# A change to a kernel

A Trainium2 kernel in raw Bass. Each change is traced through the code before it is run; then its result is given, and at the end why.

## The inputs

From the reference program:

~~~python
kernel_name = 'mk_macaron_d1_jaxref_r8_658e68'
_drawn_inputs = setup_inputs
def setup_inputs(seed: int=0):
    np.random.seed(seed)
    _w = jnp.asarray
    def _L0_attn_setup():
        import jax, jax.numpy as jnp
        import numpy as np
        D_MODEL = 128
        N_HEADS = 16
        HEAD_DIM = D_MODEL // N_HEADS
        SCALE = HEAD_DIM ** (-0.5)
        def apply_rotary(x):
            seq_len = x.shape[-2]
            freqs = 10000.0 ** (jnp.arange(0, HEAD_DIM, 2.0, dtype=jnp.float32) / HEAD_DIM)
            t = jnp.arange(seq_len, dtype=jnp.float32)
            angles = t[:, None] * freqs[None, :]
            sin = jnp.sin(angles)[None, None]
            cos = jnp.cos(angles)[None, None]
            x1, x2 = (x[..., ::2], x[..., 1::2])
            return jnp.concatenate([x1 * cos - x2 * sin, x2 * cos + x1 * sin], axis=-1)
        key = jax.random.key(seed)
        ks = jax.random.split(key, 5)
        B, T = (2, 256)
        std = D_MODEL ** (-0.5)
        return {'x': jax.random.normal(ks[0], (B, T, D_MODEL), dtype=jnp.float32), 'qkv_w': jax.random.normal(ks[1], (D_MODEL, 3 * D_MODEL), dtype=jnp.float32) * std, 'qkv_b': jnp.zeros((3 * D_MODEL,), dtype=jnp.float32), 'out_w': jax.random.normal(ks[2], (D_MODEL, D_MODEL), dtype=jnp.float32) * std, 'out_b': jnp.zeros((D_MODEL,), dtype=jnp.float32)}
    _L0_attn_in = _L0_attn_setup()
    def _L0_ffn_setup():
        import jax, jax.numpy as jnp
        import numpy as np
        B, T, C = (4, 256, 128)
        E, F, K = (8, 256, 2)
        key = jax.random.key(seed)
        k0, k1, k2, k3 = jax.random.split(key, 4)
        s = lambda d: 1.0 / np.sqrt(d)
        x = jax.random.normal(k0, (B, T, C), dtype=jnp.float32)
        Wr = jax.random.normal(k1, (E, C), dtype=jnp.float32) * s(C)
        W1 = jax.random.normal(k2, (E, 2 * F, C), dtype=jnp.float32) * s(C)
        W2 = jax.random.normal(k3, (E, C, F), dtype=jnp.float32) * s(F)
        return {'x': x, 'Wr': Wr, 'W1': W1, 'W2': W2}
    _L0_ffn_in = _L0_ffn_setup()
    _d = {'L0_attn_x': _L0_attn_in['x'], 'L0_attn_qkv_w': _L0_attn_in['qkv_w'], 'L0_attn_qkv_b': _L0_attn_in['qkv_b'], 'L0_attn_out_w': _L0_attn_in['out_w'], 'L0_attn_out_b': _L0_attn_in['out_b'], 'L0_ffn_Wr': _L0_ffn_in['Wr'], 'L0_ffn_W1': _L0_ffn_in['W1'], 'L0_ffn_W2': _L0_ffn_in['W2']}
    _x0 = _d['L0_attn_x']
    _d['L0_attn_x'] = jax.random.normal(jax.random.fold_in(jax.random.key(seed), 1), (4, 1024, 128), dtype=_x0.dtype)
    del _x0
    return _d
def setup_inputs(seed=0):
    import zlib
    import numpy as np
    out = dict(_drawn_inputs(seed))
    spreads = {'L0_attn_qkv_b': (0.0, 0.1), 'L0_attn_out_b': (0.0, 0.1)}
    factors = {}
    for name, (base, spread) in spreads.items():
        noise = np.random.default_rng([zlib.crc32(name.encode()), seed]).standard_normal(out[name].shape)
        drawn = base * np.exp(spread * noise) if base else spread * noise
        out[name] = jnp.asarray(drawn.astype(out[name].dtype))
    for name, factor in factors.items():
        out[name] = (out[name] * factor).astype(out[name].dtype)
    return out
~~~

## The kernel

This version passes the check below. Parts that the changes do not touch are left out, as marked.

~~~python
from contextlib import ExitStack
import numpy as np
import concourse.bass as bass
from concourse import mybir
F32 = mybir.dt.float32
BF16 = mybir.dt.bfloat16
F16 = mybir.dt.float16
U32 = mybir.dt.uint32
I32 = mybir.dt.int32
ALU = mybir.AluOpType
ACT = mybir.ActivationFunctionType
AX_X = mybir.AxisListType.X
P = 128
B, T, D = 4, 1024, 128
H, HD = 16, 8
E, F = 8, 256
N = B * T
EPS = 1e-5
# ... lines 19 to 22 left out
SCALE = float(HD) ** -0.5
CH = 512
TPC = CH // P
NCH = N // CH
CPB = T // CH
NH = B * H
KB = T // P
# ... lines 30 to 32 left out
GROUPS = len(K_PARTS)
STACK = GROUPS * HD
STORED = 16 * GROUPS * 2
ROWS = STACK + PARTS
HALF = 64
QUARTERS = 4
QW = T // QUARTERS
VW = 32
PIECE = H * CH // P
QSLOTS = 4
LAG = 2
PSLOTS = 8
HALVES = 2 * KB
MT_AT = 10
OUT_AT = 6
COPY_AT = 3
# ... lines 49 to 58 stand in the diff
def at_least(eng, sem, count):
    if isinstance(count, int) and count <= 0:
        return
    eng.wait_ge(sem, count)
class Banks:
    def __init__(self):
        self.key, self.row, self.out = ([{} for _ in range(QSLOTS)] for _ in range(3))
        self.key_user, self.row_user, self.out_user = ([{} for _ in range(QSLOTS)] for _ in range(3))
        ring, out = list(SCORE_BANKS), OUT_BANK
        user = {}
        for n in range(2 * QSLOTS):
            u = n % QSLOTS
            for i in range(HALVES):
# ... lines 72 to 76 left out
                if i == MT_AT:
                    self.row_user[u] = self.back(user.get(ring[0]), n)
                    self.row[u] = ring[0]
                    user[ring[0]] = ("row", n, 0)
# ... lines 81 to 85 left out
            if u == QSLOTS - 1:
                assert tuple(ring) == SCORE_BANKS and out == OUT_BANK, (ring, out)
# ... lines 88 to 90 left out
BANKS = Banks()
class Order:
    def __init__(self, eng, sem):
        self.eng, self.sem, self.base, self.k = eng, sem, 0, 0
    def start(self, base):
        self.base, self.k = base, 0
    def mark(self, ins):
        self.k += 1
        ins.then_inc(self.sem, 1)
    def wait(self):
        self.eng.wait_ge(self.sem, self.base + self.k)
    def then(self, ins):
        self.mark(ins)
        self.wait()
def steps(eng, count, per, body):
    rounds = count // per
# ... lines 107 to 113 left out
def build(nc, x_in, qkv_w, qkv_b, v_b, out_w, out_b, wr_t, w1_in, w2_t, cos_t, sin_t, out):
    q_stack = nc.dram_tensor("q_stack", (NH, STACK, T), BF16).ap()
    k_stack = nc.dram_tensor("k_stack", (NH, STACK, T), BF16).ap()
    rdens = nc.dram_tensor("rdens", (NCH, 2, H, QW), F32).ap()
    o_parts = nc.dram_tensor("o_parts", (NH, P, QW), F32).ap()
    with ExitStack() as ctx:
        def sb(name, shape, dt=F32):
            return ctx.enter_context(nc.sbuf_tensor(name, shape, dt))
        def sem(name):
            return ctx.enter_context(nc.semaphore(name))
# ... lines 124 to 132 left out
        wqkv = sb("wqkv", [P, 3, D])
        bqk = sb("bqk", [P, 2])
        bv = sb("bv", [P, D])
# ... lines 136 to 141 left out
        blank = sb("blank", [P, CH], BF16)
        expert_id = sb("expert_id", [P, E])
        X = sb("X", [P, N // P, D])
        V = sb("V", [P, B, H, KB, HD])
        stats = sb("stats", [P, 2, TPC, 6])
        mv = sb("mv", [P, 2, TPC, 2])
        var = sb("var", [P, 2, TPC])
        half_var = sb("half_var", [P, 2, TPC])
        rstd = sb("rstd", [P, 2, TPC])
        tmp = sb("tmp", [P, 2, TPC])
# ... lines 152 to 155 left out
        x2n = sb("x2n", [P, TPC, D])
        x2T = sb("x2T", [P, CH])
# ... lines 158 to 172 left out
        raw = rest
        swapped = sb("swapped", [P, 2, CH])
        Q_all = sb("Q", [P, QSLOTS // 2, T], BF16)
        K_all = sb("K", [P, QSLOTS // 2, T], BF16)
        Q = [Q_all[u // 2 * HALF:(u // 2 + 1) * HALF, u % 2, :] for u in range(QSLOTS)]
# ... lines 178 to 181 left out
        vh = sb("vh", [P, 2, KB, VW])
        mx = sb("mx", [P, 2, KB])
        negm = sb("negm", [P, 2, KB])
        mparts = sb("mparts", [P, 2, PARTS, KB], BF16)
        mrow = sb("mrow", [PARTS * KB, 2, P], BF16)
# ... lines 187 to 192 left out
        ps = ctx.enter_context(nc.psum_tensor("ps", [P, 8, 512], F32))
        hid = [ps[:, 0, :], ps[:, 1, :], ps[:, 2, :], ps[:, 3, :]]
        ypsum = [ps[:, 4 + s, :].rearrange("p (t c) -> p t c", t=TPC) for s in range(2)]
        tpsum = ps[:, 6, :]
        qk_bank = [ps[:, 7, :], tpsum]
# ... lines 198 to 211 stand in the diff
        w2_loaded = [sem(f"w2_loaded{e}") for e in range(E)]
        router_loaded = sem("router_loaded")
        w_loaded = sem("w_loaded")
        x_loaded = [sem("x_loaded0"), sem("x_loaded1"), sem("x_loaded_rest")]
# ... lines 216 to 218 left out
        moments_order = sem("moments_order")
# ... lines 220 to 241 left out
        x2n_ready = sem("x2n_ready")
        x2T_in_psum = sem("x2T_in_psum")
        x2T_ready = sem("x2T_ready")
        qk_in_psum = sem("qk_in_psum")
        v_in_psum = sem("v_in_psum")
        v_ready = sem("v_ready")
# ... lines 248 to 253 stand in the diff
        lo_ready = sem("lo_ready")
        stored = [sem("q_stored"), sem("k_stored")]
        head_loaded = [sem(f"head_loaded{u}") for u in range(QSLOTS)]
        max_in_psum = sem("max_in_psum")
        max_read = sem("max_read")
# ... lines 259 to 282 left out
        def _(sp):
            def load_x(c0, c1, done):
                sp.dma_start(X[:, TPC * c0:TPC * c1, :],
# ... lines 286 to 301 left out
            for where, weight in ((wqkv[:], qkv_w), (bqk[:], qkv_b), (bv[:], v_b.to_broadcast((P, D))), (wo[:], out_w),
                                  (bo[:], out_b.to_broadcast((P, D))), (cos[:], cos_t), (sin[:], sin_t)):
                sp.dma_start(where, weight).then_inc(w_loaded, 16)
            def store_parts(r, u, only=(0, 1), halves=(0, 1)):
                for w, stack, which in ((0, q_stack, Q_PARTS), (1, k_stack, K_PARTS)):
# ... lines 307 to 309 left out
                    for g, i in enumerate(which):
                        for a in halves:
                            row = g * HD + a * HD // 2
                            dst = stack[bass.ds(r * H, H), row:row + HD // 2, u * CH:(u + 1) * CH]
                            sp.dma_start(dst, parts[a * HALF:(a + 1) * HALF, w, i, :]).then_inc(stored[w], 16)
            def load_head(r, u):
                n = QSLOTS * r + u
                at_least(sp, probs_used, KB * (n - QSLOTS + 1))
# ... lines 318 to 350 left out
            def load_den(r, u):
                c = CPB * r + u
                at_least(sp, den_inverted, c)
                for a in range(2):
                    src = o_parts[bass.ds(r * H, H), VW * (2 * u + a) + HD, :].rearrange("h (s q) -> h s q", q=PIECE)
                    sp.dma_start(den[a * HALF:(a + 1) * HALF, :], src).then_inc(den_loaded, 16)
            def load_att(r, u):
# ... lines 358 to 364 left out
                for a in range(2):
                    at = P // QUARTERS * (2 * u + a)
                    sp.dma_start(att[:, u, a * QW:(a + 1) * QW], o_parts[bass.ds(r * H, H), at:at + HD, :]).then_inc(att_loaded[u], 16)
# ... lines 368 to 389 left out
            def store_out(c):
                sp.wait_ge(acc_done, E * (NCH + c + 1))
                row = c * CH
                sp.dma_start(out[bass.ds(row, CH), :].rearrange("(t p) d -> p t d", p=P),
                             X[:, bass.ds(c * TPC, TPC), :]).then_inc(out_stored, 16)
# ... lines 395 to 411 left out
        def _(pool):
# ... lines 413 to 417 left out
            for e in range(E):
                seq.then(nc.gpsimd.memset(expert_id[:, e:e + 1], float(e)))
            nc.gpsimd.tensor_copy(identb[:], ident[:]).then_inc(consts_ready, 1)
            def qk_sum(c, w):
                z = 2 * c + w
                pool.wait_ge(rot_ready, z + 1)
                at_least(pool, mid_ready, z - 1)
                nc.gpsimd.tensor_tensor(qf[:, w, :], rot[:, w, 0, :], rot[:, w, 1, :], ALU.add).then_inc(rot_sum, 1)
            def qk_rest(c, w):
                z = 2 * c + w
                pool.wait_ge(rot_sum, z + 1)
                pool.wait_ge(hi_ready, z + 1)
                nc.gpsimd.tensor_tensor(rest[:, w, :], qf[:, w, :], parts[:, w, 0, :], ALU.subtract).then_inc(rest_ready, 1)
            def qk_lo(c, w):
# ... lines 432 to 434 left out
                nc.gpsimd.tensor_tensor(parts[:, w, 2, :], rest[:, w, :], parts[:, w, 1, :], ALU.subtract).then_inc(lo_ready, 1)
            def split(c):
                for w in range(2):
                    qk_sum(c, w)
                    qk_rest(c, w)
                    qk_lo(c, w)
            for u in range(CPB):
                split(u)
            seq.then(nc.gpsimd.memset(vh[:], 1.0))
            seq.then(nc.gpsimd.memset(K_all[32:HALF, :, :], 1.0))
            nc.gpsimd.memset(K_all[HALF + 32:P, :, :], 1.0).then_inc(stacks_ready, 1)
            pool.wait_ge(stacks_ready, 1)
            with pool.Fori(1, NCH // CPB - 1) as r:
                for u in range(CPB):
                    split(CPB * r + u)
# ... lines 450 to 452 left out
            def max_parts(r, u):
# ... lines 454 to 456 left out
                pool.wait_ge(max_read, KB * (n + 1))
                at_least(pool, mT_in_psum, n - 1)
                alone(pool)
                seq.then(nc.gpsimd.tensor_scalar(negm[:, 0, :], mx[:, s, :], -1.0, None, ALU.mult))
                alone(pool)
                seq.then(nc.gpsimd.tensor_copy(mparts[:, s, 0, :], negm[:, 0, :]))
                seq.then(nc.gpsimd.tensor_tensor(negm[:, 1, :], negm[:, 0, :], mparts[:, s, 0, :], ALU.subtract))
                alone(pool)
                seq.then(nc.gpsimd.tensor_copy(mparts[:, s, 1, :], negm[:, 1, :]))
                nc.gpsimd.tensor_tensor(mparts[:, s, 2, :], negm[:, 1, :], mparts[:, s, 1, :], ALU.subtract).then_inc(mparts_ready, 1)
            def v_head(r, u):
                n = QSLOTS * r + u
                at_least(pool, probs_used, KB * (n - 1))
                alone(pool)
                nc.gpsimd.tensor_copy(vh[:, u % 2, :, 0:HD],
                                      V[:].rearrange("p b h k d -> p (b h) k d")[:, bass.ds(n, 1), :, :]
                                      .rearrange("p n k d -> p (n k) d")).then_inc(vh_ready, 1)
            pool.wait_ge(stacks_ready, 1)
            last_chunk = NCH - 1
            def rotate_raw(w):
                at = slice((CPB - 1) * CH, CPB * CH)
                pool.wait_ge(raw_ready, w + 1)
                z = 2 * last_chunk + w
                nc.gpsimd.tensor_tensor(rot[:, w, 0, :], raw[:, w, :], cos[:, at], ALU.mult)
# ... lines 481 to 497 stand in the diff
            for u in range(2, QSLOTS):
                head(0, u)
            with pool.Fori(1, NH // QSLOTS - 1) as r:
                for u in range(QSLOTS):
# ... lines 502 to 505 left out
        def _(sc):
            def xT_copy(p, k, bank=tpsum):
                sc.wait_ge(xT_in_psum, p + 1)
                at_least(sc, logits_in_psum, p - 1)
                nc.scalar.activation(xnT[:, k, :], bank, ACT.Copy).then_inc(xnT_ready, 1)
                at_least(sc, value_in_psum, 2 * E * (p - 1))
                nc.scalar.activation(x_hi[:, k, :], bank, ACT.Copy, scale=X_SCALE).then_inc(x_hi_ready, 1)
            def scale_rows(e):
                sc.wait_ge(w_order, W_DONE[e])
                sc.wait_ge(rows_loaded[e], 16)
                at_least(sc, wT_in_psum, e - 1)
                for k in range(BLK):
                    last = nc.scalar.activation(w1_scaled[:, e % 2, k, :], w1_rows[e][:, k, :], ACT.Copy,
                                                scale=w_scale[:, e, k:k + 1])
                last.then_inc(w_scaled, 1)
            def w_hi_part(e):
                sc.wait_ge(wT_in_psum, e + 1)
                nc.scalar.activation(w1_hi[:, e, :], wpsum[min(e, 1)], ACT.Copy).then_inc(w_hi_ready, 1)
            def x2T_copy(c):
                sc.wait_ge(x2T_in_psum, c + 1)
                at_least(sc, v_in_psum, c)
                nc.scalar.activation(x2T[:], tpsum, ACT.Copy).then_inc(x2T_ready, 1)
            def hi_part(c, w):
                sc.wait_ge(rot_sum, 2 * c + w + 1)
                at_least(sc, stored[w], STORED * c)
                nc.scalar.activation(parts[:, w, 0, :], qf[:, w, :], ACT.Copy).then_inc(hi_ready, 1)
            def mid_part(c, w):
                sc.wait_ge(rest_ready, 2 * c + w + 1)
                nc.scalar.activation(parts[:, w, 1, :], rest[:, w, :], ACT.Copy).then_inc(mid_ready, 1)
            def tanh_of_gap(p):
                sc.wait_ge(gap_ready, p + 1)
                nc.scalar.activation(tanh_gap[:], gap[:], ACT.Tanh, scale=0.5).then_inc(tanh_ready, 1)
            def ffn_chunk(p, k, more, back, weights):
                for e in range(E):
                    for j in range(2):
                        a = 2 * (E * p + e) + j
                        sc.wait_ge(gate_in_psum, a + 1)
                        at_least(sc, act_ready, a - 1)
                        nc.scalar.activation(sg[:, j, :], hid[2 * j], ACT.Silu,
                                             scale=unscale[:, e, 2 + j:3 + j]).then_inc(silu_done, 1)
                        if back is not None and e == 3 and j == 1:
                            x2T_copy(back)
# ... lines 548 to 551 left out
                    if back is not None:
                        if e == 4:
                            hi_part(back, 0)
                        if e == 5:
                            mid_part(back, 0)
                            hi_part(back, 1)
# ... lines 558 to 563 left out
            def ffn(p0, with_qkv):
# ... lines 565 to 568 left out
                with sc.Fori(1, NCH // CPB - 1) as r:
                    for u in range(CPB):
                        chunk(CPB * r + u, u)
# ... lines 572 to 574 left out
            w_hi_part(0)
            xT_copy(0, 0)
            scale_rows(1)
            tanh_of_gap(0)
            ffn(0, True)
# ... lines 580 to 594 stand in the diff
                if not (isinstance(r, int) and r == 0 and u < 2):
                    back = (u - 2) % QSLOTS
                    sc.wait_ge(mrow_loaded[back], 16 * (r + (1 if u >= 2 else 0)))
                nc.scalar.activation(mrow[:, u % 2, :], mpsum[beside], ACT.Copy).then_inc(mrow_ready, 1)
            def o_copy(r, u):
                n = QSLOTS * r + u
                sc.wait_ge(probs_used, KB * (n + 1))
                if not (isinstance(r, int) and r == 0 and u < 2):
                    sc.wait_ge(ot_stored[u % 2], 16 * (2 * r + u // 2))
                nc.scalar.activation(ot[:, u % 2, :], opsum[u], ACT.Copy).then_inc(ot_ready, 1)
            def head(r, u, more=True, first=False):
                n = QSLOTS * r + u
                for i in range(HALVES):
# ... lines 608 to 610 left out
                    sc.wait_ge(scores_in_psum, HALVES * n + i + 1)
                    if j == 0:
                        at_least(sc, probs_used, KB * (n - 1) + kb + 1)
# ... lines 614 to 617 left out
                    if first and i == 3:
                        hi_part(NCH - 1, 1)
                    if first and i == 7:
                        mid_part(NCH - 1, 0)
                    if first and i == HALVES - 1:
# ... lines 623 to 629 stand in the diff
                for u in range(QSLOTS):
                    head(r, u)
            for u in range(QSLOTS):
                head(NH // QSLOTS - 1, u, more=u < QSLOTS - 1)
            tanh_of_gap(NCH)
# ... lines 635 to 637 left out
        def _(pe):
            def transposes(xs, bank=tpsum):
                for t in range(TPC):
                    last = nc.tensor.transpose(bank[:, t * P:(t + 1) * P], xs[:, t, :], ident[:])
                return last
            def x_transposes(p, k, rotated, bank=tpsum):
                pe.wait_ge(xn_ready, p + 1)
                at_least(pe, rot_ready, 2 * rotated)
                at_least(pe, x_lo_ready, p)
                transposes(xn[:, k, :, :], bank).then_inc(xT_in_psum, 1)
# ... lines 648 to 656 left out
            def x2_transposes(c):
                pe.wait_ge(x2n_ready, c + 1)
                at_least(pe, rot_ready, 2 * c)
                transposes(x2n).then_inc(x2T_in_psum, 1)
            def q_or_k(c, w):
                pe.wait_ge(x2T_ready, c + 1)
                if not w:
                    at_least(pe, route_ready, c)
                nc.tensor.matmul(qk_bank[w], wqkv[:, w, :], x2T[:], start=True, stop=True).then_inc(qk_in_psum, 1)
            def values(c, last=False):
                if last:
                    pe.wait_ge(raw_ready, 1)
                else:
                    pe.wait_ge(rot_ready, 2 * c + 1)
                for t in range(TPC):
                    last = nc.tensor.matmul(mpsum_all[:, t * P:(t + 1) * P], x2T[:, t * P:(t + 1) * P], wqkv[:, 2, :],
                                            start=True, stop=True)
                last.then_inc(v_in_psum, 1)
            def router(p, k, valued, bank=rpsum):
                pe.wait_ge(xnT_ready, p + 1)
                at_least(pe, v_ready, valued)
                at_least(pe, gap_ready, p)
                if isinstance(p, int) and p == 1:
                    pe.wait_ge(w_lo_ready, E)
                for t in range(TPC):
                    last = nc.tensor.matmul(bank[:, t, :], xnT[:, k, t * P:(t + 1) * P], wr[:], start=True, stop=True)
                last.then_inc(logits_in_psum, 1)
            def expert_out(m, e):
                pe.wait_ge(act_ready, 2 * m + 2)
                at_least(pe, acc_done, m - 1)
# ... lines 687 to 692 left out
            def out_projection(c, bank=tpsum):
                pe.wait_ge(attn_ready, c + 1)
                for t in range(TPC):
                    last = nc.tensor.matmul(bank[:, t * P:(t + 1) * P], attn[:, t * P:(t + 1) * P], wo[:], start=True, stop=True)
                last.then_inc(proj_in_psum, 1)
            def hidden(bank, e, at, k):
                for n, (w, x) in enumerate(((w1_hi, x_hi), (w1_hi, x_lo), (w1_lo, x_hi))):
                    last = nc.tensor.matmul(bank, w[:, e, at:at + P], x[:, k, :], start=(n == 0), stop=(n == 2))
                return last
            def first_max_scores(t):
                if t < 2:
# ... lines 704 to 712 stand in the diff
                done = 0 if back is None else back + 1
                for e in range(E):
                    m = E * p + e
                    if e == 0:
# ... lines 717 to 719 left out
                    for j in range(2):
                        a = 2 * m + j
                        at_least(pe, silu_done, a - 1)
                        hidden(hid[2 * j], e, F + j * P, k).then_inc(gate_in_psum, 1)
                        at_least(pe, act_ready, a - 1)
# ... lines 725 to 727 left out
                        if back is not None and e == 3 and j == 1:
                            x2_transposes(back)
# ... lines 730 to 737 left out
                    if back is not None:
                        if e == 3:
                            q_or_k(back, 0)
                        if e == 4:
                            q_or_k(back, 1)
                        if e == 5:
                            values(back)
# ... lines 745 to 748 left out
            def ffn(p0, attended):
# ... lines 750 to 761 left out
                with pe.Fori(1, NCH // CPB - 1) as r:
                    for u in range(CPB):
                        chunk(CPB * r + u, u)
# ... lines 765 to 768 left out
                expert_out(E * (p0 + NCH) - 1, E - 1)
            pe.wait_ge(router_loaded, 16)
            pe.wait_ge(consts_ready, 1)
            ffn(0, False)
# ... lines 773 to 791 stand in the diff
                t, half = i // 2, i % 2
                n = QSLOTS * r + u
                if half == 0:
                    pe.wait_ge(max_read, KB * n + t - 1)
                last = nc.tensor.matmul(maxps[t % 2][:, half, :], Q[u][0:STACK, t * P:(t + 1) * P],
                                        K[u][0:STACK, half * CH:(half + 1) * CH], start=True, stop=True)
                if half == 1:
                    last.then_inc(max_in_psum, 1)
            def bank_free(n, last):
                what, dn, i = last
                if what == "key":
                    at_least(pe, probs_ready, HALVES * (n + dn) + i + 1)
                elif what == "row":
                    pe.wait_ge(mrow_ready, n + dn + 2)
                else:
                    at_least(pe, ot_ready, n + dn + 1)
            def max_transpose(r, u, beside, first=False):
                n = QSLOTS * r + u
                pe.wait_ge(mparts_ready, n + 1)
                if not first:
                    bank_free(n - 1, BANKS.row_user[beside])
                nc.tensor.transpose(mpsum[beside], mparts[:, u % 2, :, :].rearrange("p i t -> p (i t)"),
                                    identb[:]).then_inc(mT_in_psum, 1)
            def key_scores(r, u, i, row):
# ... lines 816 to 819 left out
                last = BANKS.key_user[u][i]
                bank_free(n, BANKS.row_user[u] if last == ("row", 0, 0) and not row else last)
                nc.tensor.matmul(score[u][i], K[u][0:ROWS, kb * P:(kb + 1) * P],
                                 Q[u][0:ROWS, j * CH:(j + 1) * CH], start=True, stop=True).then_inc(scores_in_psum, 1)
            def weigh_values(r, u, kb):
                n = QSLOTS * r + u
                if kb == 0:
                    what, dn, i = BANKS.out_user[u]
                    assert (what, dn) == ("key", 0) and i >= 1
                    pe.wait_ge(probs_ready, HALVES * n + i + 1)
                    pe.wait_ge(vh_ready, n + 1)
                else:
                    pe.wait_ge(probs_ready, HALVES * n + 2 * kb + 2)
                for c in range(QUARTERS):
                    last = nc.tensor.matmul(opsum[u][VW * c:VW * (c + 1), :], vh[:, u % 2, kb, :],
# ... lines 835 to 850 stand in the diff
                    kb, j = i // 2, i % 2
                    if i == HALVES - 1 and ahead:
                        operands(r + (u + 3) // QSLOTS, (u + 3) % QSLOTS)
                    if i == MT_AT and row:
                        max_transpose(r + (u + 1) // QSLOTS, (u + 1) % QSLOTS, u)
                    key_scores(r, u, i, row)
# ... lines 857 to 860 left out
                    elif j == 1 and not first:
                        weigh_values(r + (u - 1) // QSLOTS, (u - 1) % QSLOTS, KB + kb - LAG)
                    if early == 0 and i == 5:
                        pe.wait_ge(max_read, KB * NH)
# ... lines 865 to 874 left out
            for u in range(QSLOTS):
                head(NH // QSLOTS - 1, u, maxes=u < 2, row=u < 3, early=u - 2, ahead=u < 1)
            for kb in range(KB - LAG, KB):
# ... lines 878 to 883 left out
        def _(dve):
            moment, rsqrt = Order(dve, moments_order), Order(dve, rsqrt_order)
            picks, weights = Order(dve, route_order), Order(dve, w_order)
            MOMENT_OPS = 2 * TPC
            RSQRT_OPS = 4 + 3 * NEWTON
# ... lines 889 to 891 left out
            def flat(c, t):
                return X[:, tile_of(c, t), :].rearrange("p a d -> p (a d)")
            def moments(i, c, kind):
                moment.start(i * MOMENT_OPS)
                alone(dve)
                for t in range(TPC):
                    moment.mark(nc.vector.bn_stats(stats[:, kind, t, :], flat(c, t)))
                moment.wait()
                alone(dve)
                for t in range(TPC):
                    moment.mark(nc.vector.bn_aggr(mv[:, kind, t, :], stats[:, kind, t, :]))
                moment.wait()
            def inverse_std(i, first, last):
                rsqrt.start(i * RSQRT_OPS)
                v, h, y, w = (x[:, first:last + 1, :] for x in (var, half_var, rstd, tmp))
                rsqrt.then(nc.vector.tensor_scalar(v, mv[:, first:last + 1, :, 1], EPS, None, ALU.add))
                rsqrt.mark(nc.vector.tensor_scalar(h, v, -0.5, None, ALU.mult))
                rsqrt.then(nc.vector.tensor_scalar(w.bitcast(I32), v.bitcast(I32), 1, None, ALU.arith_shift_right))
                rsqrt.then(nc.vector.tensor_scalar(y.bitcast(I32), w.bitcast(I32), -1.0, float(0x5F3759DF),
                                                   ALU.mult, ALU.add))
                for _ in range(NEWTON):
                    rsqrt.then(nc.vector.tensor_tensor(w, y, y, ALU.mult))
                    rsqrt.then(nc.vector.tensor_tensor(w, w, h, ALU.mult))
                    rsqrt.then(nc.vector.scalar_tensor_tensor(out=y, in0=w, scalar=1.5, in1=y, op0=ALU.add, op1=ALU.mult))
                assert rsqrt.k == RSQRT_OPS, (rsqrt.k, RSQRT_OPS)
# ... lines 917 to 924 left out
            def norm2(c):
                at_least(dve, x2T_in_psum, c)
                norm_apply(c, 1, x2n, x2n_ready)
            def x_lo_part(p, k, bank=tpsum):
                dve.wait_ge(x_hi_ready, p + 1)
                at_least(dve, value_in_psum, 2 * E * (p - 1))
                nc.vector.scalar_tensor_tensor(out=x_lo[:, k, :], in0=bank, scalar=X_SCALE, in1=x_hi[:, k, :],
                                               op0=ALU.mult, op1=ALU.subtract).then_inc(x_lo_ready, 1)
# ... lines 933 to 948 left out
            def w_lo_part(e):
                dve.wait_ge(w_hi_ready, e + 1)
                nc.vector.tensor_tensor(w1_lo[:, e, :], wpsum[min(e, 1)], w1_hi[:, e, :], ALU.subtract).then_inc(w_lo_ready, 1)
            def find_top(p, bank=rpsum):
# ... lines 953 to 959 left out
                nc.vector.tensor_tensor(gap[:], top[:, :, 0], top[:, :, 1], ALU.subtract).then_inc(gap_ready, 1)
# ... lines 961 to 965 left out
            def route(p, k):
# ... lines 967 to 971 left out
                each = (P, 2, TPC, E)
                picks.then(nc.vector.tensor_tensor(pick[:], expert_id[:].unsqueeze(1).unsqueeze(1).to_broadcast(each),
                                                   top_idf[:].unsqueeze(3).to_broadcast(each), ALU.is_equal))
                picks.then(nc.vector.tensor_tensor(pick[:], pick[:], wt[:].unsqueeze(3).to_broadcast(each), ALU.mult))
                assert picks.k == ROUTE_OPS, (picks.k, ROUTE_OPS)
                nc.vector.tensor_tensor(rw[:, k, :, :], pick[:, 0, :, :], pick[:, 1, :, :], ALU.add).then_inc(route_ready, 1)
                dve.wait_ge(route_ready, p + 1)
            def gated(f, e, weights=False):
                for j in range(2):
# ... lines 981 to 984 left out
                    at_least(dve, y_in_psum, m - 1)
                    nc.vector.scalar_tensor_tensor(out=act[:, e % 2, j, :], in0=hid[2 * j + 1],
                                                   scalar=unscale[:, e, j:j + 1], in1=sg[:, j, :],
                                                   op0=ALU.mult, op1=ALU.mult).then_inc(act_ready, 1)
                    if weights and j == 0:
                        w_lo_part(e + 1)
            def accumulate(m, e, c, k):
                dve.wait_ge(y_in_psum, m + 1)
                at_least(dve, acc_done, m)
                for t in range(TPC):
                    xt = X[:, tile_of(c, t), :].rearrange("p a d -> p (a d)")
                    last = nc.vector.scalar_tensor_tensor(out=xt, in0=ypsum[e % 2][:, t, :], scalar=rw[:, k, t, e:e + 1],
                                                          in1=xt, op0=ALU.mult, op1=ALU.add)
                last.then_inc(acc_done, 1)
            def invert_denominator(c):
                dve.wait_ge(den_loaded, 32 * (c + 1))
                at_least(dve, rden_stored, 16 * c)
                alone(dve)
                nc.vector.reciprocal(rden_thin[:], den[:]).then_inc(den_inverted, 1)
            def norm_attention(r, u):
                c = CPB * r + u
                dve.wait_ge(att_loaded[u], 64 * (r + 1))
                at_least(dve, proj_in_psum, c)
                nc.vector.tensor_tensor(attn[:], att[:, u, :], rden[:, u, :], ALU.mult).then_inc(attn_ready, 1)
            def add_attention(c, bank=tpsum):
                dve.wait_ge(proj_in_psum, c + 1)
                xs = X[:, bass.ds(c * TPC, TPC), :].rearrange("p t d -> p (t d)")
                nc.vector.tensor_tensor(xs, bank, xs, ALU.add).then_inc(add_order, 1)
                dve.wait_ge(add_order, c + 1)
            def rotate(c, u, w):
                z = 2 * c + w
                dve.wait_ge(qk_in_psum, z + 1)
                at_least(dve, rot_sum, z - 1)
                at = slice(u * CH, (u + 1) * CH)
                nc.vector.scalar_tensor_tensor(out=rot[:, w, 0, :], in0=qk_bank[w], scalar=bqk[:, w:w + 1],
                                               in1=cos[:, at], op0=ALU.add, op1=ALU.mult)
                for half in range(2):
                    src, dst = slice(half * HALF, (half + 1) * HALF), slice((1 - half) * HALF, (2 - half) * HALF)
                    last = nc.vector.scalar_tensor_tensor(out=rot[dst, w, 1, :], in0=qk_bank[w][src, :],
                                                          scalar=bqk[src, w:w + 1], in1=sin[src, at],
                                                          op0=ALU.add, op1=ALU.mult)
                last.then_inc(rot_ready, 1)
            def keep_values(c, b, u):
                dve.wait_ge(v_in_psum, c + 1)
                v_at = V[:, bass.ds(b, 1), :, u * TPC:(u + 1) * TPC, :].rearrange("p b h t d -> p t (b h) d")
                each = bv[:].rearrange("p (h d) -> p h d", h=H).unsqueeze(1).to_broadcast((P, TPC, H, HD))
                nc.vector.tensor_tensor(v_at, vpsum[:], each, ALU.add).then_inc(v_ready, 1)
            def add_bias(c):
                xs = X[:, bass.ds(c * TPC, TPC), :]
                nc.vector.tensor_tensor(xs, xs, bo[:].unsqueeze(1).to_broadcast((P, TPC, D)), ALU.add).then_inc(bias_added, 1)
            def tile_max(n, u, t, pair):
                dve.wait_ge(max_in_psum, KB * n + t + 1)
# ... lines 1037 to 1043 stand in the diff
                attended = p0 > 0
                back = not attended and not first
                rb, ub = (r, 0) if u else (r - 1, 1)
                for e in range(E):
                    gated(p, e, weights=first and not attended and e < E - 1)
                    if first and not attended and e in (0, 3):
                        row_scales(*W_GROUPS[3 if e == 0 else 4])
                    if back and e == 2:
                        norm2(c - 1)
# ... lines 1053 to 1062 left out
                    if not attended:
# ... lines 1064 to 1069 left out
                        if e == (2 if first else 1):
                            inverse_std(c + 1, 0 if more else 1, 1 if back else 0)
# ... lines 1072 to 1078 left out
                        if e == 5 and back:
                            keep_values(c - 1, rb, ub)
                    if attended and more:
                        if e == 1:
                            norm_attention(r + u, 1 - u)
                            if ahead:
                                invert_denominator(c + 2)
                        if e == 2:
# ... lines 1087 to 1093 stand in the diff
                            if first:
                                dve.wait_ge(x_loaded[2], 16)
                            moments(2 * c + 2, c + 2, 0)
                    if e == 7 and more:
                        find_top(p + 1)
            def ffn(p0):
                rounds = NCH // CPB
# ... lines 1101 to 1104 left out
                with dve.Fori(1, rounds - 1) as r:
                    for u in range(CPB):
# ... lines 1107 to 1116 left out
            inverse_std(0, 0, 0)
# ... lines 1118 to 1120 left out
            x_lo_part(0, 0)
            row_scales(*W_GROUPS[2])
            find_top(0)
            route(0, 0)
            ffn(0)
# ... lines 1126 to 1136 stand in the diff
                for t in range(KB):
                    tile_max(n, u, t, maxps[t % 2])
            for u in range(1, QSLOTS):
                head_max(0, u)
            with dve.Fori(1, NH // QSLOTS - 1) as r:
# ... lines 1142 to 1145 left out
                if u == 1:
                    invert_denominator(0)
            add_bias(last_chunk)
            dve.wait_ge(bias_added, NCH)
# ... lines 1150 to 1156 stand in the diff
            find_top(NCH, early_r)
            route(NCH, 0)
            ffn(NCH)
_IN = ["x_in", "qkv_w", "qkv_b", "v_b", "out_w", "out_b", "wr_t", "w1_in", "w2_t", "cos_t", "sin_t"]
def rotary_tables():
    half = HD // 2
    freq = (np.float32(10000.0) ** (np.arange(0, HD, 2, dtype=np.float32) / np.float32(HD))).astype(np.float32)
    angle = (np.arange(T, dtype=np.float32)[None, :] * freq[:, None]).astype(np.float64)
    c, s = np.cos(angle).astype(np.float32), np.sin(angle).astype(np.float32)
    cos_t = np.tile(c, (2 * H, 1))
    sin_t = np.concatenate([np.tile(s, (H, 1)), np.tile(-s, (H, 1))])
    assert cos_t.shape == (H * 2 * half, T)
    return np.ascontiguousarray(cos_t), np.ascontiguousarray(sin_t)
def kernel(L0_attn_x, L0_attn_qkv_w, L0_attn_qkv_b, L0_attn_out_w, L0_attn_out_b, L0_ffn_Wr, L0_ffn_W1, L0_ffn_W2):
    import concourse.bacc as bacc
    from concourse.bass_utils import run_bass_kernel_spmd
    dims = np.arange(D).reshape(H, HD)
# ... lines 1174 to 1197 left out
    return result.results[0]["out"].reshape(B, T, D)
~~~

## The check

Each version is built for the chip and then run in the instruction-level simulator with its race detector on. The run must end, and the outputs must be finite and agree with the reference within bounds. A version can fail by a data race, a semaphore race, a deadlock, NaN or inf, wrong values, a read of memory that it has not written, or a refusal by the build. The simulator fills memory that was never written with NaN and refuses most reads of bytes that still belong to an earlier tile.

## Change 1, to the kernel above

~~~diff
--- before.py
+++ after.py
@@ -49,10 +49,10 @@
 SCORE_BANKS = (0, 1, 2)
 OUT_BANK = 7
 MAX_BANK = 3
-FIRST_PAIRS = 2
-BLANKS = 20
+FIRST_PAIRS = (0, 2, 0, 2, 4, 0, 4, 0)
+BLANKS = 12
 FEW_BLANKS = 2
-FIRST_MT_AT = 4
+FIRST_MT_AT = 6
 W_GROUPS = ((0, 1), (1, 2), (2, 4), (4, 6), (6, 8))
 W_DONE = [sum(4 + b - a for a, b in W_GROUPS if a <= e) for e in range(E)]
 NEWTON = 3
@@ -198,14 +198,16 @@
         early_t = ps[:, 4, :]
         early_r = ps[:, 5, 0:TPC * E].rearrange("p (t e) -> p t e", t=TPC)
         mpsum_all = ps[:, 7, :]
-        idle_bank = ps[:, 4, :]
-        free_score = ps[:, [s for s in SCORE_BANKS if s != BANKS.row[0]][0], :]
+        last_v = V[:, B - 1, :, (CPB - 1) * TPC:CPB * TPC, :].rearrange("p h t d -> p t h d")
+        last_qk_bank = [ps[:, 7, :], ps[:, 0, :]]
+        blank_bank = ps[:, 2, :]
+        assert BANKS.row[0] == 1
         wpsum = [ps[:, 4, :], mpsum_all]
         rpsum = ps[:, 7, 0:TPC * E].rearrange("p (t e) -> p t e", t=TPC)
         vpsum = ps[:, 7, :].rearrange("p (t h d) -> p t h d", t=TPC, h=H)
         score = [[ps[:, BANKS.key[u][i], :] for i in range(HALVES)] for u in range(QSLOTS)]
         maxps = [ps[:, MAX_BANK + 2 * s:MAX_BANK + 2 * s + 2, :] for s in range(2)]
-        first_maxps = [ps[:, 2 * s:2 * s + 2, :] for s in range(FIRST_PAIRS)]
+        first_maxps = [ps[:, b:b + 2, :] for b in FIRST_PAIRS]
         mpsum = [ps[0:PARTS * KB, BANKS.row[u], 0:P // 2].bitcast(BF16) for u in range(QSLOTS)]
         opsum = [ps[:, BANKS.out[u], 0:QW] for u in range(QSLOTS)]
         rows_loaded = [sem(f"rows_loaded{e}") for e in range(E)]
@@ -248,6 +250,8 @@
         rot_ready = sem("rot_ready")
         rot_sum = sem("rot_sum")
         raw_ready = sem("raw_ready")
+        last_norm_order = sem("last_norm_order")
+        last_v_copied = sem("last_v_copied")
         hi_ready = sem("hi_ready")
         rest_ready = sem("rest_ready")
         mid_ready = sem("mid_ready")
@@ -481,17 +485,41 @@
                 nc.gpsimd.tensor_tensor(rot[:, w, 1, :], swapped[:, w, :], sin[:, at], ALU.mult).then_inc(rot_ready, 1)
                 pool.wait_ge(rot_ready, z + 1)
                 nc.gpsimd.tensor_tensor(qf[:, w, :], rot[:, w, 0, :], rot[:, w, 1, :], ALU.subtract).then_inc(rot_sum, 1)
-            rotate_raw(0)
+            def last_norm():
+                norm = Order(pool, last_norm_order)
+                pool.wait_ge(moments_order, 2 * NCH * 2 * TPC)
+                v, h, y, w = (x[:, 1, :] for x in (var, half_var, rstd, tmp))
+                norm.then(nc.gpsimd.tensor_scalar(v, mv[:, 1, :, 1], EPS, None, ALU.add))
+                norm.mark(nc.gpsimd.tensor_scalar(h, v, -0.5, None, ALU.mult))
+                norm.then(nc.gpsimd.tensor_scalar(y.bitcast(I32), v.bitcast(I32), -0.5, float(0x5F3759DF), ALU.mult, ALU.add))
+                for _ in range(NEWTON):
+                    norm.then(nc.gpsimd.tensor_tensor(w, y, y, ALU.mult))
+                    norm.then(nc.gpsimd.tensor_tensor(w, w, h, ALU.mult))
+                    norm.then(nc.gpsimd.tensor_scalar(w, w, 1.5, None, ALU.add))
+                    norm.then(nc.gpsimd.tensor_tensor(y, w, y, ALU.mult))
+                pool.wait_ge(x2T_in_psum, last_chunk)
+                for t in range(TPC):
+                    last = nc.gpsimd.tensor_scalar(x2n[:, t, :], X[:, last_chunk * TPC + t, :], mv[:, 1, t, 0:1], rstd[:, 1, t:t + 1],
+                                                   ALU.subtract, ALU.mult)
+                last.then_inc(x2n_ready, 1)
+            def last_v_bias():
+                pool.wait_ge(last_v_copied, 1)
+                each = bv[:].rearrange("p (h d) -> p h d", h=H).unsqueeze(1).to_broadcast((P, TPC, H, HD))
+                nc.gpsimd.tensor_tensor(last_v, last_v, each, ALU.add).then_inc(v_ready, 1)
+            last_norm()
             max_parts(0, 0)
-            rotate_raw(1)
-            qk_rest(last_chunk, 0)
-            pool.wait_ge(v_ready, NCH)
+            pool.wait_ge(v_ready, NCH - 1)
             def head(r, u):
                 if not (isinstance(r, int) and r == 0 and u == 0):
                     max_parts(r, u)
                 v_head(r, u)
             head(0, 0)
+            rotate_raw(0)
+            rotate_raw(1)
             head(0, 1)
+            last_v_bias()
+            pool.wait_ge(v_ready, NCH)
+            qk_rest(last_chunk, 0)
             qk_rest(last_chunk, 1)
             qk_lo(last_chunk, 0)
             qk_lo(last_chunk, 1)
@@ -580,15 +608,15 @@
             def qk_copy(w):
                 sc.wait_ge(qk_in_psum, 2 * (NCH - 1) + w + 1)
                 sc.wait_ge(lo_ready, 2 * (NCH - 1))
-                nc.scalar.activation(raw[:, w, :], qk_bank[w], ACT.Identity, bias=bqk[:, w:w + 1])
+                bank = last_qk_bank[w]
+                nc.scalar.activation(raw[:, w, :], bank, ACT.Identity, bias=bqk[:, w:w + 1])
                 for half in range(2):
                     src, dst = slice(half * HALF, (half + 1) * HALF), slice((1 - half) * HALF, (2 - half) * HALF)
-                    last = nc.scalar.activation(swapped[dst, w, :], qk_bank[w][src, :], ACT.Identity, bias=bqk[src, w:w + 1])
+                    last = nc.scalar.activation(swapped[dst, w, :], bank[src, :], ACT.Identity, bias=bqk[src, w:w + 1])
                 last.then_inc(raw_ready, 1)
-            x2T_copy(NCH - 1)
-            qk_copy(0)
-            qk_copy(1)
-            hi_part(NCH - 1, 0)
+            def last_v_copy():
+                sc.wait_ge(v_in_psum, NCH)
+                nc.scalar.activation(last_v, vpsum, ACT.Copy).then_inc(last_v_copied, 1)
             def mrow_copy(r, u, beside):
                 n = QSLOTS * r + u
                 sc.wait_ge(mT_in_psum, n + 1)
@@ -623,7 +651,12 @@
                         mid_part(NCH - 1, 1)
                     if i == 5 and not more:
                         xT_copy(NCH, 0, early_t)
+            x2T_copy(NCH - 1)
+            qk_copy(0)
             mrow_copy(0, 0, 0)
+            qk_copy(1)
+            last_v_copy()
+            hi_part(NCH - 1, 0)
             for u in range(QSLOTS):
                 head(0, u, first=(u == 0))
             with sc.Fori(1, NH // QSLOTS - 1) as r:
@@ -704,9 +737,10 @@
                     pe.wait_ge(silu_done, 2 * E * NCH - 1 + t)
                     pe.wait_ge(act_ready, 2 * E * NCH - 1 + t)
                     pe.wait_ge(head_loaded[0], 32)
-                at_least(pe, max_read, t - FIRST_PAIRS + 1)
+                users = [s for s in range(t) if FIRST_PAIRS[s] == FIRST_PAIRS[t]]
+                at_least(pe, max_read, users[-1] + 1 if users else 0)
                 for j in range(2):
-                    last = nc.tensor.matmul(first_maxps[t % FIRST_PAIRS][:, j, :], Q[0][0:STACK, t * P:(t + 1) * P],
+                    last = nc.tensor.matmul(first_maxps[t][:, j, :], Q[0][0:STACK, t * P:(t + 1) * P],
                                             K[0][0:STACK, j * CH:(j + 1) * CH], start=True, stop=True)
                 last.then_inc(max_in_psum, 1)
             def ffn_chunk(p, k, first, more, back, proj, loads, maxes=False):
@@ -773,19 +807,23 @@
             def blanks(count, bank):
                 for _ in range(count):
                     nc.tensor.matmul(bank, blank[:, 0:P], blank[:], start=True, stop=True)
+            def blanks(count, bank):
+                for _ in range(count):
+                    nc.tensor.matmul(bank, blank[:, 0:P], blank[:], start=True, stop=True)
+            def last_q_or_k(w):
+                pe.wait_ge(x2T_ready, NCH)
+                if w:
+                    pe.wait_ge(max_read, KB)
+                nc.tensor.matmul(last_qk_bank[w], wqkv[:, w, :], x2T[:], start=True, stop=True).then_inc(qk_in_psum, 1)
             for t in range(2, KB):
                 if t == 4:
+                    pe.wait_ge(v_ready, NCH - 1)
+                    blanks(BLANKS, last_qk_bank[0])
                     pe.wait_ge(acc_done, E * NCH)
-                    blanks(BLANKS, idle_bank)
-                    x2_transposes(NCH - 1)
-                if t == 5:
-                    q_or_k(NCH - 1, 0)
-                    q_or_k(NCH - 1, 1)
                 first_max_scores(t)
-                if t >= 4:
-                    blanks(FEW_BLANKS, idle_bank)
-            values(NCH - 1, last=True)
-            blanks(FEW_BLANKS, idle_bank)
+                if t > 4:
+                    blanks(FEW_BLANKS, last_qk_bank[0])
+            x2_transposes(NCH - 1)
             def operands(r, u):
                 pe.wait_ge(head_loaded[u], 32 * (r + 1))
             def max_scores(r, u, i):
@@ -835,16 +873,22 @@
                                             probs[:, kb % PSLOTS, c * QW:(c + 1) * QW],
                                             start=(kb == 0), stop=(kb == KB - 1), skip_group_check=True)
                 last.then_inc(probs_used, 1)
-            pe.wait_ge(max_read, KB)
-            pe.wait_ge(raw_ready, 2)
+            pe.wait_ge(max_read, KB - 1)
             pe.wait_ge(head_loaded[1], 32)
             for i in range(HALVES):
+                if i == 2:
+                    last_q_or_k(0)
+                if i == 4:
+                    last_q_or_k(1)
                 if i == FIRST_MT_AT:
                     max_transpose(0, 0, 0, first=True)
+                if i == 10:
+                    values(NCH - 1, last=True)
                 max_scores(0, 1, i)
-                if i % 2:
-                    blanks(FEW_BLANKS, free_score)
-            pe.wait_ge(v_ready, NCH)
+                if i % 2 and i > 5:
+                    blanks(FEW_BLANKS, blank_bank)
+            pe.wait_ge(raw_ready, 2)
+            pe.wait_ge(last_v_copied, 1)
             operands(0, 2)
             def head(r, u, maxes=True, row=True, first=False, early=None, ahead=True):
                 for i in range(HALVES):
@@ -1037,7 +1081,7 @@
                 nc.vector.tensor_reduce(mx[:, u % 2, t:t + 1], pair.rearrange("p a b -> p (a b)"), AX_X,
                                         ALU.max).then_inc(max_read, 1)
             def first_max(t):
-                tile_max(0, 0, t, first_maxps[t % FIRST_PAIRS])
+                tile_max(0, 0, t, first_maxps[t])
             def ffn_chunk(p0, r, u, first=False, more=True, route_now=True, ahead=True, maxes=False):
                 c = CPB * r + u
                 p, k = p0 + c, u
@@ -1087,7 +1131,7 @@
                             add_attention(c + 1)
                             moments(2 * NCH + 1 + c, c + 1, 0)
                         if e == 3:
-                            inverse_std(NCH + 3 + c, 0, 0)
+                            inverse_std(NCH + 2 + c, 0, 0)
                     if e == 6 and more:
                         x_lo_part(p + 1, 1 - k)
                         if not attended and ahead:
@@ -1126,11 +1170,8 @@
             last_chunk = NCH - 1
             dve.wait_ge(acc_done, E * NCH)
             moments(2 * NCH - 1, last_chunk, 1)
-            inverse_std(NCH + 1, 1, 1)
-            norm2(last_chunk)
             for t in range(2, KB):
                 first_max(t)
-            keep_values(last_chunk, B - 1, 1)
             def head_max(r, u):
                 n = QSLOTS * r + u
                 at_least(dve, mparts_ready, n - 1)
@@ -1150,7 +1191,7 @@
             norm_attention(0, 0)
             add_attention(0, early_t)
             moments(2 * NCH, 0, 0)
-            inverse_std(NCH + 2, 0, 0)
+            inverse_std(NCH + 1, 0, 0)
             invert_denominator(1)
             norm1(0, NCH, 0)
             x_lo_part(NCH, 0, early_t)
~~~

### Trace

1. The diff, in order.
   - Constants: `FIRST_PAIRS` becomes a tuple of start banks, `BLANKS` 12, `FIRST_MT_AT` 6.
   - PSUM names: `last_qk_bank` (banks 7 and 0), `blank_bank` (2), an assert on row bank 1, and eight `first_maxps` pairs; beside them `last_v`, a view of `V`.
   - Semaphores: `last_norm_order`, `last_v_copied`.
   - Pool: `last_norm`, `last_v_bias`, and rotation moved behind `head(0, 0)`.
   - ACT: `qk_copy` reads the new banks, `last_v_copy` is new, and `mrow_copy(0,0,0)` moves between the two copies.
   - PE: new first-max waits, `last_q_or_k`, and transposes, projections and values moved.
   - DVE: the last norm2 and `keep_values` are removed, and rsqrt indices drop by one.

2. First-max pairs. Starts by t are 0,2,0,2,4,0,4,0. The waits `users[-1] + 1` give t=2: 1, t=3: 2, t=4: none, t=5: users 0,2 so 3, t=6: 5, t=7: users 0,2,5 so 6. Each equals the `max_read` count after the last reader of that pair. Banks 4 and 5 at t=4 were `ypsum`, last read by `accumulate`; `pe.wait_ge(acc_done, E * NCH)` stands before t=4's matmul. Banks 0-3 keep the silu/act waits of 127 and 128.

3. Blanks in bank 7. Could they hit a live `rpsum`, q or value bank? They follow `pe.wait_ge(v_ready, NCH - 1)`, the seventh `keep_values`. DVE's bank-7 reads in `rotate(6, ..)` are needed before `values(6)` through `rot_ready`. No router follows in the last chunk (`more` false). Bank 7 is idle there.

4. Pool's norm. `moments(2*NCH-1)` starts at 15*8 = 120 and ends at 128; Pool waits 2*8*2*4 = 128. That count needs all DVE marks, so `mv[:,1]` is complete. DVE's older reads of `rstd[:,1]` (norm2 of chunk 6, chunk 7's e==2) are earlier in DVE's strict FIFO. Later DVE `inverse_std` calls are (0, 0), so slot 1 belongs to Pool alone.

5. Arithmetic. v becomes var+EPS and h = -0.5v. The seed is bits*(-0.5)+0x5F3759DF: for v=1, 1597463007-532676608 = 1064786399, the usual magic seed, and fp32 rounding of integers costs some tens of ulps. Newton is w=y*y, w*=h, w+=1.5, y=w*y, three rounds. The unwaited `mark` for h is covered by the next `then`, which waits for 3. The Trainium skill's GPSIMD page warns that consecutive Pool instructions are no barrier between cores; here each dependent read has a semaphore wait, and operands stay in their own partitions. All operands are SBUF, so Pool may use them.

6. `x2n` overwrite. PE's chunk-6 transposes read it; `pool.wait_ge(x2T_in_psum, last_chunk)` asks for 7. PE waits `x2n_ready` 8, whose eighth increment follows DVE's seven causally. Does DVE's `add_bias(last_chunk)` race with Pool's read of X? It follows head maxima that wait on `mparts_ready`, raised by Pool after `last_norm`.

7. Bank 6. `x2_transposes(7)` waits `rot_ready` 14, so `rotate(6,1)` has read it. The new max loop writes `maxps[1]` (banks 5, 6) from i=2. Before i=2's matmul, `last_q_or_k(0)` waits `x2T_ready` 8, so ACT has left bank 6.

8. Max loop by hand.
   - i=0,1: banks 3 and 4 with `max_read` >= 7; t=6 (banks 4, 5) is read, and t=7 sits in 0, 1.
   - i=2: q into bank 7, blanks there being earlier on PE.
   - i=4: k into bank 0 after `max_read` 8, so t=7 is read.
   - i=6: transpose into bank 1, also free after 8.
   - i=7 on: blanks in bank 2, last read at t=3.
   - i=10: values into bank 7 after `raw_ready` 1, so `qk_copy(0)` is done reading.

9. Entry to `head(0,0)`. The removed `v_ready` wait guarded bank 7; `last_v_copied` 1 now does. Bank 0 is guarded by `raw_ready` 2. Bank 1 holds the row until `mrow_copy`; the key scores need that row, though the operand wait lies in omitted lines that are unchanged.

10. A deadlock over ACT's new order? ACT waits in turn x2T_in_psum 8, qk 15, mT 1 (PE i=6), qk 16 (i=4), v 8 (i=10), rot_sum 15. PE up to i=10 needs mparts 1 and raw 1. Pool gives mparts 1 right after `max_read` 8. PE reaches i=15 with only DVE's maxima, and `head_max(0,1)` waits on `mparts_ready` 0. Pool's `rotate_raw(1)` needs raw 2, which ACT gives after the mrow copy. No cycle appears.

11. Split tail. Pool runs `head(0,1)` (max_read 16, met before PE's head), then the bias, then `qk_rest(7,0)`. ACT's head 0 takes `hi_part(7,1)` at i=3 (rot_sum 16, already issued), `mid_part(7,0)` at i=7 (rest 15), and `mid_part(7,1)` at the end (rest 16, whose hi 16 came at i=3). The order is feasible. `raw` aliases `rest`: `qk_copy` waits lo_ready 14, and `qk_rest` follows the rotation, which waited on `rot_ready`, and itself waits on `rot_sum`.

12. V. `last_v` is [P,4,16,8], as is `vpsum`; three free dims fit. ACT writes batch 3, tiles 4-7; Pool adds `bv` after `last_v_copied`. Heads 0 and 1 read batch 0, which `v_ready` 7 covers; batch 3 is first read at n=48, after `v_ready` 8 on Pool. The ACT write is fp32 into SBUF.

13. rsqrt indices. DVE issues 0, then 1..8, then 9 (`NCH+1`), then 10+c. With the removed call the 13-step bases stay contiguous, so no wait exceeds its count.

14. Small items. The second `def blanks` repeats the first. `idle_bank` and `free_score` have no printed use left. `BANKS.row[0] == 1` rests on omitted ring lines; with ring (0,1,2), bank 1 at position 10 is plausible (10 mod 3 = 1), and the old `free_score` expression does not contradict it.

15. Weighing. No fault was found. The riskiest new access is the max loop writing bank 6 just after the last transposes sat there; `pe.wait_ge(x2T_ready, NCH)` in `last_q_or_k(0)` closes it. The remaining doubt is in the omitted lines and in Pool's int32-view `tensor_scalar`. The forecast is a pass.

Verdict before the run: it passes the check (chance of passing: 85 in 100).

### Result

The version passed the check.

## Why change 1 passed

A near version failed with a data race:

~~~text
PsumBankConflict: PSUM bank conflict (core 0): PE WRITE(ps) and the earlier DVE READ(ps) both use PSUM bank 2, partitions 0-31, and nothing orders them: the earlier instruction is DVE instruction #921 and engine PE is only synchronized with DVE instructions through #920.
Prior Instruction I-9735 : DVE TensorReduce wait:S[max_in_psum]>=4 out=[dt.float32@mx_set+3:[[16, 128], [1, 1]]] in=[dt.float32@ps_set+1024:[[4096, 128], [1, 1024]]] op=AluOpType.max axis=AxisListType.X  update:S[max_read]++1
[cut]
~~~

From that version to this one:

~~~diff
--- before.py
+++ after.py
@@ -498,4 +498,5 @@
                     norm.then(nc.gpsimd.tensor_scalar(w, w, 1.5, None, ALU.add))
                     norm.then(nc.gpsimd.tensor_tensor(y, w, y, ALU.mult))
+                pool.wait_ge(x2T_in_psum, last_chunk)
                 for t in range(TPC):
                     last = nc.gpsimd.tensor_scalar(x2n[:, t, :], X[:, last_chunk * TPC + t, :], mv[:, 1, t, 0:1], rstd[:, 1, t:t + 1],
@@ -822,5 +823,5 @@
                 first_max_scores(t)
                 if t > 4:
-                    blanks(FEW_BLANKS, blank_bank)
+                    blanks(FEW_BLANKS, last_qk_bank[0])
             x2_transposes(NCH - 1)
             def operands(r, u):
~~~

The place most likely to break is the filler matmuls issued while first-head maxima are still being read. With `FIRST_PAIRS = (0, 2, 0, 2, 4, 0, 4, 0)`, PE at t=5 waits only for `max_read` 3, because the earlier users of banks 0 and 1 are t=0 and t=2. The reduce for t=3, which brings `max_read` to 4, may still be reading banks 2 and 3.

The near version put the filler after t=5 in `blank_bank`, bank 2. The message shows this gap. The DVE reduce waits `max_in_psum` 4, so it is t=3; it starts at float 1024 (bank 2) and covers 1024 floats. PE is ordered only through #920, while this reduce is #921. The PE instruction is cut from the message, but the printed code leaves one candidate: after the wait for 3 at t=5 and before the wait for 5 at t=6, the only PE writes to bank 2 in the near version are the blanks after t=5. The other differing line, `pool.wait_ge(x2T_in_psum, last_chunk)`, holds Pool's write of `x2n` and has no part in this conflict.

The passing line `blanks(FEW_BLANKS, last_qk_bank[0])` writes bank 7. Its last reader, `keep_values` for chunk 6, is covered by `pe.wait_ge(v_ready, NCH - 1)`. Bank 2 receives blanks only from i=7, after PE waited for `max_read` 8.

The deciding rule, from the message and the Trainium skill's PSUM page, is that a PE write and a DVE read of one bank and quadrant must be ordered.

The trace in hindsight. The forecast was right. Steps 2, 3 and 8 decided it: the t=5 wait of 3, bank 7 idle behind `v_ready` 7, and bank 2 reused only after `max_read` 8. Step 15 named bank 6 as the riskiest access, but the near run broke at bank 2, at blanks after t=5 that this version sends to bank 7; step 8 covers only the later reuse of bank 2, from i=7. Step 14 rested on left-out ring lines for `BANKS.row[0] == 1`; the build settles that. The simulator pass also settles its acceptance of Pool's int32-view `tensor_scalar`; behaviour on a chip was not run.

To carry over. When per-tile PSUM waits are tailored to each pair's own earlier users, check every filler matmul issued between them: its bank's last reader must be covered by the semaphore count already waited for at that trip, here 3 at t=5 against the 4 that bank 2 needs.
